# A change to a kernel

A Trainium2 kernel in raw Bass. Each change is traced through the code before it is run; then its result is given, and at the end why.

## The inputs

From the reference program:

~~~python
kernel_name = 'mk_macaron_d4_jaxref_r8_e5b5d1'
~~~

The reference program's inputs, by name, type and shape:

~~~text
L0_attn_hidden_states: float32 [1, 1024, 256]
L0_attn_Wq: float32 [128, 256]
L0_attn_Wk: float32 [32, 256]
L0_attn_Wv: float32 [32, 256]
L0_attn_Wo: float32 [256, 128]
L0_attn_v_emb0: float32 [128]
L0_attn_v_emb1: float32 [128]
L0_attn_tau: float32 []
L0_ffn_wq_gate: int32 [704, 256]
L0_ffn_s_gate: float32 [704]
L0_ffn_wq_up: int32 [704, 256]
L0_ffn_s_up: float32 [704]
L0_ffn_wq_down: int32 [256, 704]
L0_ffn_s_down: float32 [256]
L1_attn_A_log: float32 [256, 16]
L1_attn_x_proj_w: float32 [32, 256]
L1_attn_x_proj_b: float32 [32]
L1_attn_dt_proj_w: float32 [256, 256]
L1_attn_dt_proj_b: float32 [256]
L1_attn_out_proj_w: float32 [256, 256]
L1_attn_out_proj_b: float32 [256]
L1_ffn_w_router: float32 [256, 16]
L1_ffn_we1: float32 [16, 256, 128]
L1_ffn_we3: float32 [16, 256, 128]
L1_ffn_we2: float32 [16, 128, 256]
L1_ffn_ws1: float32 [256, 512]
L1_ffn_ws3: float32 [256, 512]
L1_ffn_ws2: float32 [512, 256]
L2_attn_Wq: float32 [192, 256]
L2_attn_Wk: float32 [192, 256]
L2_attn_Wv: float32 [384, 256]
L2_attn_Wb: float32 [6, 256]
L2_attn_Wa: float32 [6, 256]
L2_attn_A_log: float32 [6]
L2_attn_dt_bias: float32 [6]
L2_attn_conv_wq: float32 [192, 4]
L2_attn_conv_wk: float32 [192, 4]
L2_attn_conv_wv: float32 [384, 4]
L2_attn_Wg: float32 [384, 256]
L2_attn_norm_w: float32 [64]
L2_attn_Wo: float32 [256, 384]
L2_ffn_ln_w: float32 [256]
L2_ffn_ff_ln_w: float32 [256]
L2_ffn_wq: float32 [256, 2048]
L2_ffn_wk: float32 [256, 512]
L2_ffn_wv: float32 [256, 512]
L2_ffn_wo: float32 [2048, 256]
L2_ffn_wg: float32 [256, 16]
L2_ffn_w1: float32 [16, 256, 256]
L2_ffn_w3: float32 [16, 256, 256]
L2_ffn_w2: float32 [16, 256, 256]
L3_attn_A_l: float32 [32, 32]
L3_attn_r_l: float32 [1]
L3_attn_B_l: float32 [32, 32]
L3_attn_C_l: float32 [32, 32]
L3_ffn_Wr: float32 [256, 8]
L3_ffn_Wg: float32 [8, 256, 256]
L3_ffn_Wu: float32 [8, 256, 256]
L3_ffn_Wd: float32 [8, 256, 256]
~~~

## The kernel

This version passes the check below. Parts that the changes do not touch are left out, as marked.

~~~python
from contextlib import ExitStack
import concourse.bass as bass
import numpy as np
from concourse import mybir
F32 = mybir.dt.float32
F32R = mybir.dt.float32r
BF16 = mybir.dt.bfloat16
I32 = mybir.dt.int32
ALU = mybir.AluOpType
ACT = mybir.ActivationFunctionType
AX = mybir.AxisListType
P = 128
T = 1024
D = 256
NT = T // P
KD = D // P
HALF = 512
# ... lines 18 to 45 left out
    def sb(self, name, shape, dt=F32):
        return self.stack.enter_context(self.nc.sbuf_tensor(name + self.tag, shape, dt))
    def ps(self, name, shape):
        return self.stack.enter_context(self.nc.psum_tensor(name + self.tag, shape, F32))
    def sem(self, name):
        s = self.nc.alloc_semaphore(name + self.tag)
        self.sems.append(s)
        return s
# ... lines 54 to 91 left out
class Norm:
    def __init__(self, s, core, kind, weight=None):
# ... lines 94 to 96 left out
        self.rows = s.sb("rows", [P, NT, D]) if kind == "both" else core.xn
# ... lines 98 to 107 left out
        if weight is not None:
            self.wcol = s.sb("wcol", [P, KD])
            self.w_loaded = s.sem("norm_weight_loaded")
    def load(self, sp):
        if self.weight is not None:
            sp.dma_start(self.wcol[:], self.core.dram[self.weight]).then_inc(self.w_loaded, 16)
    def tiles(self, half):
        return slice(half * 4, half * 4 + 4)
    def dve(self, dve):
# ... lines 117 to 129 left out
        for half in range(NH):
# ... lines 131 to 140 left out
            for t in range(half * 4, half * 4 + 4, 2):
# ... lines 142 to 144 left out
                else:
                    r = int(self.kind == "both")
# ... lines 147 to 149 left out
    def act(self, act, between=lambda: None):
# ... lines 151 to 164 left out
        for half in range(NH):
            act.wait_ge(self.shift_ready, half + 1)
            for t in range(half * 4 + 1, half * 4 + 4, 2):
                r = int(self.kind == "both")
# ... lines 169 to 192 left out
def layernorm(core, kind="plain", weight=None):
# ... lines 194 to 197 left out
    with s.block() as block:
# ... lines 199 to 202 left out
        def _(dve):
            norm.dve(dve)
            for half in range(NH):
                dve.wait_ge(norm.turned, half + 1)
                if weight is None:
# ... lines 208 to 214 left out
        def _(act):
            norm.act(act)
            if weight is not None:
                act.wait_ge(norm.w_loaded, 16)
            for half in range(NH):
                act.wait_ge(norm.turned, half + 1)
                nc.scalar.activation(xnT[:, 0, half * HALF:(half + 1) * HALF], psT[:, half, 0, :], ACT.Copy,
                                     scale=norm.wcol[:, 0:1] if weight is not None else 1.0)
        if kind == "both":
# ... lines 224 to 230 left out
class Router:
    def __init__(self, s, core, name, experts, top, gain, rest=0, rest_gain=0.0):
# ... lines 233 to 247 left out
        (self.loaded, self.rounded, self.split, self.lgT_ps, self.lgT_sb, self.logits, self.rel, self.exps, self.gates, self.gT_ps, self.gT_sb,
# ... lines 249 to 263 left out
    def round_weights(self, act):
        act.wait_ge(self.loaded, 16)
        self.nc.scalar.activation(self.w[0][:], self.wr[:], ACT.Copy).then_inc(self.rounded, 1)
    def split_weights(self, dve):
        if self.rest:
            self.nc.vector.memset(self.restrow[:], self.rest_gain).then_inc(self.rest_set, 1)
        dve.wait_ge(self.rounded, 1)
# ... lines 271 to 332 left out
def norm_ffn(core, weights, chunks, gates_per_pair, routing=None, kind="plain", norm_weight=None):
# ... lines 334 to 339 left out
    W = 3 * D
# ... lines 341 to 375 left out
    def cols(half):
        return slice(half * HALF, (half + 1) * HALF)
    with s.block() as block:
# ... lines 379 to 429 left out
        def _(pe):
# ... lines 431 to 434 left out
            def up(i, u, first):
# ... lines 436 to 444 left out
                for g in range(2):
                    for n, (wp, xp, k) in enumerate(terms):
                        last = nc.tensor.matmul(psU[:, u % 2, g, :], wp[:, j, g * D + k * P:g * D + (k + 1) * P],
                                                xp[:, k, cols(half)], start=n == 0, stop=n == len(terms) - 1)
# ... lines 449 to 487 left out
        def _(act):
# ... lines 489 to 509 left out
            if norm_weight is not None:
                act.wait_ge(norm.w_loaded, 16)
            for half in range(NH):
                act.wait_ge(norm.turned, half + 1)
                for k in range(KD):
                    nc.scalar.activation(xr[0][:, k, cols(half)], psU[:, half, k, :], ACT.Copy,
                                         scale=norm.wcol[:, k:k + 1] if norm_weight is not None else 1.0).then_inc(x_round, 1)
# ... lines 517 to 551 left out
        def _(dve):
# ... lines 553 to 555 left out
            for half in range(NH):
                for k in range(KD):
                    dve.wait_ge(x_round, 2 * half + k + 1)
                    first_part = xr[0][:, k, cols(half)].bitcast(F32)
                    if norm_weight is None:
                        done = nc.vector.tensor_tensor(xr[1][:, k, cols(half)], psU[:, half, k, :], first_part, ALU.subtract)
                    else:
                        done = nc.vector.scalar_tensor_tensor(xr[1][:, k, cols(half)], psU[:, half, k, :],
# ... lines 564 to 582 left out
            def weigh(i, u, first):
# ... lines 584 to 589 left out
                nc.vector.tensor_tensor(hid[:, u % 2, :], prod[:, u, :], gate[:, j, cols(half)],
# ... lines 591 to 620 left out
def l3_attention(core):
# ... lines 622 to 628 left out
    att = s.sb("att", [P, KD, D])
# ... lines 630 to 632 left out
    psS = s.ps("psS", [P, KD, D])
# ... lines 634 to 639 left out
    with s.block() as block:
# ... lines 641 to 645 left out
        def _(pe):
# ... lines 647 to 651 left out
            for k in range(KD):
                last = nc.tensor.matmul(psS[:, k, :], uw[:, 0, k * P:(k + 1) * P], uw[:, 1, :], start=True,
# ... lines 654 to 664 left out
        def _(act):
# ... lines 666 to 668 left out
            nc.scalar.activation(att[:], psS[:], ACT.Relu).then_inc(relus, 1)
# ... lines 670 to 688 left out
def l1_scan(core):
# ... lines 690 to 725 left out
    with s.block() as block:
# ... lines 727 to 776 left out
        def _(act):
# ... lines 778 to 783 left out
            for c in range(KD):
                for half in range(NH):
                    act.wait_ge(dt_ps, 2 * c + half + 1)
                    to = slice(half * HALF, (half + 1) * HALF)
# ... lines 788 to 847 left out
                dve.wait_ge(dbx_done, u + 1)
                dve.wait_ge(da_done, u + 1)
                if u >= 2:
                    dve.wait_ge(hc_done, u - 1)
                nc.vector.tensor_tensor_scan(hs[:, c, :], whole(psP[:, c, :, :]), dbx[:, c, :], 0.0, ALU.mult,
                                             ALU.add).then_inc(scan_done, 1)
            dve.wait_ge(biased, 1)
            xb = x[:, :, :].rearrange("p (b t) d -> p b (t d)", b=4)
            for b in range(4):
                dve.wait_ge(out_ps, b + 1)
                nc.vector.tensor_tensor(xb[:, b, :], psP[:, b // 2, b % 2, :], xb[:, b, :], ALU.add)
    s.close()
class GroupAttention:
    UNITS = 4 * NT
    ORDER = (4, 3, 5, 2, 6, 1, 7, 0)
    PLACES = 10
    def __init__(self, s, nc, ident, dv, mask, hooks):
        self.nc, self.ident, self.dv, self.mask, self.hooks = nc, ident, dv, mask, hooks
        self.q = s.sb("q_parts", [P, 4, T], F32R)
        self.k = [s.sb(f"k_part{m}", [P, T], F32R) for m in range(2)]
        self.k0 = [s.sb(f"first_keys_part{m}", [P, 2 * P], F32R) for m in range(2)]
        self.v = s.sb("v_parts", [P, NT, P], F32R)
        self.p = s.sb("probs", [P, 4, T])
        self.pT = [s.sb(f"probsT_part{m}", [P, self.PLACES, 4, P], F32R) for m in range(2)]
        self.shift = s.sb("o_second", [dv, HALF])
        self.negmax = s.sb("neg_max", [P, self.UNITS])
        self.rowsum = s.sb("row_sum", [P, self.UNITS])
        self.rinv = s.sb("row_inverse", [P, self.UNITS])
        self.ident16 = s.sb("ident_bf16", [P, P], BF16)
        self.mask16 = s.sb("mask_bf16", [P, P], BF16)
        self.psS = s.ps("psS", [P, 2, 2, HALF])
        self.psT = s.ps("psT", [P, 2, HALF])
        self.psO = s.ps("psO", [P, HALF])
        (self.const16, self.scored, self.maxed, self.exped, self.inverted, self.scaled, self.valued, self.shifted,
         self.kept) = (s.sem(n) for n in (
             "bf16_constants", "scores_done", "max_done", "exp_done", "inverse_done", "probs_scaled", "pv_done",
             "o_second_done", "o_done_plus_one"))
        self.turned = [s.sem(f"transposed{b}") for b in range(2)]
        self.first = [s.sem(f"first_part{b}") for b in range(2)]
        self.emptied = [s.sem(f"second_part{b}") for b in range(2)]
        self.listed = []
        chunk = 0
        for n in range(self.UNITS):
            k = -(-self.blocks(n) // 4)
            self.listed.append(list(range(chunk, chunk + k)))
            chunk += k
        self.per_group, self.per_bank = chunk, chunk // 2
        assert chunk % 2 == 0
    def tile(self, n):
        return self.ORDER[n // 4 % NT]
    def blocks(self, n):
        return self.tile(n) + 1
    def chunks(self, n):
        return [c + self.per_group * (n // self.UNITS) for c in self.listed[n % self.UNITS]]
    def place(self, quad):
        return 0 if quad % 2 else self.PLACES - self.blocks(4 * quad)
    def constants(self, dve):
        nc = self.nc
        nc.vector.tensor_copy(self.ident16[:], self.ident[:])
        nc.vector.tensor_copy(self.mask16[:], self.mask[:]).then_inc(self.const16, 1)
        dve.sem_inc(self.kept, 1)
    def run(self, engine, groups, start, step):
        start()
        for s in range(-6, 0):
            step(0, s, False)
        with engine.Fori(0, groups - 1) as g:
            for s in range(self.UNITS):
                step(g, s, False)
        for s in range(self.UNITS):
            step(groups - 1, s, True)
    def exists(self, n, last):
        return 0 <= n and not (last and n >= self.UNITS)
    def pe(self, pe, groups):
        nc = self.nc
        def scores(g, n, last):
            if not self.exists(n, last):
                return
            self.hooks.before_scores(pe, g, n)
            if n >= 2:
                pe.wait_ge(self.exped, self.UNITS * g + n - 1)
# ... lines 928 to 933 stand in the diff
                nc.tensor.matmul(out[:, 0:w], queries, keys[0][:, b * HALF:b * HALF + w], start=True, stop=False)
# ... lines 935 to 942 stand in the diff
                return
            pe.wait_ge(self.scaled, self.UNITS * g + n + 1)
            for j, c in enumerate(self.chunks(n)):
                if c >= 2:
                    pe.wait_ge(self.emptied[c % 2], self.per_bank * g + c // 2)
                for b in range(4 * j, min(self.blocks(n), 4 * j + 4)):
                    done = nc.tensor.transpose(self.psT[:, c % 2, (b % 4) * P:(b % 4 + 1) * P],
                                               self.p[:, n % 4, b * P:(b + 1) * P], self.ident[:])
                done.then_inc(self.turned[c % 2], 1)
        def values(g, s):
            quad, r = s // 4, s % 4
            if s < 0 or r == 3:
                return
            blocks = self.blocks(s)
            lo, hi = r * blocks // 3, (r + 1) * blocks // 3
            if lo == 0 and hi > 0:
                done = self.chunks(4 * quad + 3)[-1]
                for c in (done - 1, done):
                    pe.wait_ge(self.emptied[c % 2], self.per_bank * g + c // 2 + 1)
                pe.wait_ge(self.kept, NT * g + quad + 1)
            for i in range(lo, hi):
                b = blocks - 1 - i
                self.hooks.before_values(pe, g, quad, b)
                for m in range(2):
                    last = nc.tensor.matmul(
                        self.psO[:], self.v[:, b, :],
                        self.pT[m][:, self.place(quad) + b, :, :].rearrange("p h w -> p (h w)"),
                        start=i == 0 and m == 0, stop=i == blocks - 1 and m == 1)
            if r == 2:
                last.then_inc(self.valued, 1)
        def start():
            scores(0, 0, False)
            scores(0, 1, False)
        def step(g, s, last):
            scores(g, s + 8, last)
            turn(g, s + 4, last)
            values(g, s)
            self.hooks.pe_step(pe, g, s, last)
        self.run(pe, groups, start, step)
    def act(self, act, groups):
        nc = self.nc
        def exp(g, n, last):
            if not self.exists(n, last):
                return
            act.wait_ge(self.maxed, self.UNITS * g + n + 1)
            if n >= 4:
                c = self.chunks(n - 4)[-1]
                act.wait_ge(self.turned[c % 2], self.per_bank * g + c // 2 + 1)
            w, at = self.blocks(n) * P, n % self.UNITS
            scores = self.psS[:, n % 2, :, :].rearrange("p b w -> p (b w)")
            nc.scalar.activation(self.p[:, n % 4, 0:w], scores[:, 0:w], ACT.Exp, bias=self.negmax[:, at:at + 1],
                                 accum_out=self.rowsum[:, at:at + 1]).then_inc(self.exped, 1)
        def step(g, s, last):
            if s % 4 == 3 and s > 0:
                act.wait_ge(self.valued, NT * g + s // 4 + 1)
                act.wait_ge(self.kept, NT * g + s // 4 + 1)
                nc.scalar.activation(self.shift[:], self.psO[64:64 + self.dv, :], ACT.Copy).then_inc(self.shifted, 1)
            exp(g, s + 7, last)
            n = s + 4
            if self.exists(n, last):
                for j, c in enumerate(self.chunks(n)):
                    act.wait_ge(self.turned[c % 2], self.per_bank * g + c // 2 + 1)
                    if n >= 8:
                        act.wait_ge(self.valued, NT * g + n // 4 - 1)
                    out, in_ = self.piece(0, n, j, c)
                    nc.scalar.activation(out, in_, ACT.Copy).then_inc(self.first[c % 2], 1)
            self.hooks.act_step(act, g, s, last)
        self.run(act, groups, lambda: exp(0, 0, False), step)
    def piece(self, m, n, j, c):
        b, e = 4 * j, min(self.blocks(n), 4 * j + 4)
        at = self.place(n // 4)
        return (self.pT[m][:, at + b:at + e, n % 4, :],
                self.psT[:, c % 2, 0:(e - b) * P].rearrange("p (b w) -> p b w", w=P))
    def pool(self, pool, groups):
        def step(g, s, last):
            n = s + 6
            if self.exists(n, last):
                pool.wait_ge(self.inverted, self.UNITS * g + n + 1)
                w, at = self.blocks(n) * P, n % self.UNITS
                self.nc.gpsimd.tensor_tensor(self.p[:, n % 4, 0:w], self.p[:, n % 4, 0:w],
                                             self.rinv[:, at:at + 1].to_broadcast([P, w]),
                                             ALU.mult).then_inc(self.scaled, 1)
            self.hooks.pool_step(pool, g, s, last)
        self.run(pool, groups, lambda: None, step)
    def dve(self, dve, groups):
        nc = self.nc
        def maximum(g, n, last):
            if not self.exists(n, last):
                return
            dve.wait_ge(self.scored, self.UNITS * g + n + 1)
            scores, at = self.psS[:, n % 2, :, :].rearrange("p b w -> p (b w)"), n % self.UNITS
            nc.vector.tensor_reduce(self.negmax[:, at:at + 1], scores[:, 0:self.blocks(n) * P], AX.X, ALU.max,
                                    negate=True).then_inc(self.maxed, 1)
        def start():
            maximum(0, 0, False)
            maximum(0, 1, False)
        def step(g, s, last):
            n = s + 6
            if self.exists(n, last):
                dve.wait_ge(self.exped, self.UNITS * g + n + 1)
                at = n % self.UNITS
                nc.vector.reciprocal(self.rinv[:, at:at + 1], self.rowsum[:, at:at + 1]).then_inc(self.inverted, 1)
            maximum(g, s + 8, last)
            if s % 4 == 3 and s > 0:
                dve.wait_ge(self.shifted, NT * g + s // 4 + 1)
                for half in range(2):
                    pick = lambda ap: ap.rearrange("p (k h w) -> p k h w", h=2, w=P)[:, :, half, :]
                    done = self.hooks.keep(dve, g, self.tile(s), half, pick(self.psO[0:self.dv, :]),
                                           pick(self.shift[:]))
                done.then_inc(self.kept, 1)
            n = s + 4
            if self.exists(n, last):
                for j, c in enumerate(self.chunks(n)):
                    dve.wait_ge(self.first[c % 2], self.per_bank * g + c // 2 + 1)
                    out, in_ = self.piece(1, n, j, c)
                    first, _ = self.piece(0, n, j, c)
                    nc.vector.tensor_tensor(out, in_, first.bitcast(F32), ALU.subtract).then_inc(
                        self.emptied[c % 2], 1)
# ... lines 1061 to 1066 stand in the diff
        pass
    def pe_step(self, pe, g, s, last):
        pass
    def act_step(self, act, g, s, last):
        pass
    def pool_step(self, pool, g, s, last):
        pass
    def dve_step(self, dve, g, s, last):
        pass
class Splits(Hooks):
    PIECES = ((None, 1), (None, 0), (0, 1), (1, 1), (0, 0), (1, 0))
    FIRST_KEYS = len(PIECES)
    ROUND_AT = {20: (0, 1), 21: (2,), 22: (3,), 24: (4,), 25: (5,), 26: (FIRST_KEYS,)}
    SPLIT_AT = {21: 0, 22: 2, 23: 3, 25: 4, 26: 5, 27: FIRST_KEYS}
    def setup(self, s, nc, att, v_all, dv):
        self.nc, self.att, self.v_all, self.dv = nc, att, v_all, dv
        self.rounded, self.split, self.part_split, self.k_split, self.v_round, self.v_split = (s.sem(n) for n in (
            "pieces_rounded", "pieces_split", "even_head_split", "first_keys_split", "v_rounded", "v_split"))
    def before_scores(self, pe, g, n):
        to, n = g + n // 32, n % 32
        if n == 0:
            pe.wait_ge(self.k_split, to + 1)
        if n in (0, 2, 4, 6):
            pe.wait_ge(self.split, 6 * to + 2 + n // 2)
        if n == 28:
            pe.wait_ge(self.split, 6 * to + 6)
    def before_values(self, pe, g, quad, b):
        if quad == 0 and b == self.att.blocks(0) - 1:
            pe.wait_ge(self.v_split, 2 * g + 1)
        if quad == 0 and b == 0:
            pe.wait_ge(self.v_split, 2 * g + 2)
    def split_order(self, i):
        return max(i, 1)
    def pool_split(self, pool, to, i, before):
        pool.wait_ge(self.rounded, 7 * to + i + 1)
        if i == self.FIRST_KEYS:
            pool.wait_ge(self.k_split, to + 1)
        before()
        self.split_piece(pool, to, i).then_inc(self.split, 1)
        pool.wait_ge(self.split, 6 * to + self.split_order(i))
    def round_values(self, to, blocks):
        self.nc.gpsimd.tensor_copy(self.att.v[:, blocks, 0:self.dv],
                                   self.v_all[:, blocks, bass.ds(to * self.dv, self.dv)]).then_inc(self.v_round, 1)
    def split_values(self, dve, to, part, blocks):
        dve.wait_ge(self.v_round, 2 * to + part + 1)
        self.nc.vector.tensor_tensor(self.att.v[:, blocks, 64:64 + self.dv],
                                     self.v_all[:, blocks, bass.ds(to * self.dv, self.dv)],
                                     self.att.v[:, blocks, 0:self.dv].bitcast(F32),
                                     ALU.subtract).then_inc(self.v_split, 1)
    def split_first_keys(self, dve, to):
        dve.wait_ge(self.rounded, 7 * to + 2)
        self.split_piece(dve, to, 1).then_inc(self.k_split, 1)
    def act_start(self, act):
        self.whole_ready(act, 0)
        for i in range(self.FIRST_KEYS + 1):
            self.round_piece(0, i).then_inc(self.rounded, 1)
    def pool_start(self, pool):
        self.round_values(0, slice(1, NT))
        self.round_values(0, slice(0, 1))
        for i in (0, 2, 3, 4, 5, self.FIRST_KEYS):
            self.pool_split(pool, 0, i, lambda: pool.wait_ge(self.v_round, 2))
    def dve_start(self, dve):
        self.split_values(dve, 0, 0, slice(1, NT))
        self.split_values(dve, 0, 1, slice(0, 1))
        self.split_first_keys(dve, 0)
    def act_step(self, act, g, s, last):
        if last or s not in self.ROUND_AT:
            return
        for i in self.ROUND_AT[s]:
            if i == 0:
                self.whole_ready(act, g + 1)
            act.wait_ge(self.att.scored, 32 * g + (28 if i < 4 else 32))
            self.round_piece(g + 1, i).then_inc(self.rounded, 1)
    def pool_step(self, pool, g, s, last):
        if last:
            return
        if s in self.SPLIT_AT:
            self.pool_split(pool, g + 1, self.SPLIT_AT[s], lambda: pool.wait_ge(self.att.scaled, 32 * g + s + 7))
        if s == 28:
            pool.wait_ge(self.att.valued, NT * g + 7)
            self.round_values(g + 1, slice(1, NT))
        if s == 31:
            pool.wait_ge(self.att.valued, NT * g + 8)
            self.round_values(g + 1, slice(0, 1))
    def dve_step(self, dve, g, s, last):
        if last:
            return
        if s == 21:
            self.split_first_keys(dve, g + 1)
        if s == 29:
            self.split_values(dve, g + 1, 0, slice(1, NT))
        if s == 31:
            self.split_values(dve, g + 1, 1, slice(0, 1))
class L2Hooks(Splits):
    PROJECT = (1, 3, 5, 7, 10, 13)
    OUTPUT = (4, 8, 12, 16, 20, 24, 28, 31)
    JOBS = sorted([(s, "project", u) for u, s in enumerate(PROJECT)] + [(s, "output", q) for q, s in enumerate(OUTPUT)])
    UNITS = len(PROJECT)
    SWAPPED_AT = {s + 2: u for u, s in enumerate(PROJECT)}
    ADD_AT = {s + 3: u for u, s in enumerate(PROJECT)}
    def __init__(self, core, s):
        nc = core.nc
        self.core, self.hT, self.acc = core, core.xnT, core.acc
# ... lines 1170 to 1175 stand in the diff
        self.swap = s.sb("qk_swapped", [P, 2, HALF])
        self.whole = s.sb("qk_whole", [P, 6, HALF])
        self.share = s.ps("share", [P, HALF])
        (self.wp_loaded, self.wo_loaded, self.share_ps, self.share_read, self.raw_done, self.rotated,
         self.whole_done) = (s.sem(n) for n in (
             "w_group_loaded", "w_o_loaded", "share_psum", "share_read", "raw_copied", "rotated", "qk_whole_done"))
        self.swap_loaded = [s.sem(f"swap_loaded{i}") for i in range(2)]
    def jobs_before(self, g, s, last):
        jobs = [j for j in self.JOBS if not last or j[1] == "output"]
        return self.UNITS + len(self.JOBS) * g + sum(j[0] < s for j in jobs)
    def job(self, s, last):
        for at, kind, j in self.JOBS:
# ... lines 1188 to 1193 stand in the diff
    def slot(self, u):
        which, half = self.unit(u)
        return 2 * which + half
    def project(self, u, out):
        which, half = self.unit(u)
        at, step = (KD * D, P) if which == 0 else ((which - 1) * P, D)
        for k in range(KD):
            w = at + k * step
            done = self.nc.tensor.matmul(out, self.wp[:, w:w + P], self.hT[:, k, half * HALF:(half + 1) * HALF],
                                         start=k == 0, stop=k == KD - 1)
        done.then_inc(self.share_ps, 1)
    def table(self, u, r):
        half = self.unit(u)[1]
        return self.rope[:, r, half * HALF:(half + 1) * HALF]
    def multiply(self, out, in_, u, r):
        if self.unit(u)[0] == 0:
            return self.nc.vector.tensor_tensor(out, in_, self.table(u, r), ALU.mult)
        return self.nc.vector.scalar_tensor_tensor(out, in_, 0.125, self.table(u, r), ALU.mult, ALU.mult)
    def rotate(self, dve, to, u, bank):
        if u >= 2 or not isinstance(to, int):
            dve.wait_ge(self.whole_done, self.UNITS * to + u - 1)
        dve.wait_ge(self.raw_done, self.UNITS * to + u + 1)
        self.multiply(self.rot[:, u % 2, 0, :], bank, u, 0).then_inc(self.share_read, 1)
    def rotate_swapped(self, dve, to, u):
        dve.wait_ge(self.swap_loaded[u % 2], 64 * (self.UNITS // 2 * to + u // 2 + 1))
        self.multiply(self.rot[:, u % 2, 1, :], self.swap[:, u % 2, :], u, 1).then_inc(self.rotated, 1)
    def copy_raw(self, act, to, u, bank):
        if u >= 2 or not isinstance(to, int):
            act.wait_ge(self.rotated, self.UNITS * to + u - 1)
        self.nc.scalar.activation(self.raw[:, u % 2, :], bank, ACT.Copy).then_inc(self.raw_done, 1)
    def swap_halves(self, sp, to, u):
        sp.wait_ge(self.raw_done, self.UNITS * to + u + 1)
        for b in range(4):
            rows, other = slice(32 * b, 32 * b + 32), slice(32 * (b ^ 1), 32 * (b ^ 1) + 32)
            sp.dma_start(self.swap[rows, u % 2, :], self.raw[other, u % 2, :]).then_inc(self.swap_loaded[u % 2], 16)
    def add(self, pool, to, u):
        pool.wait_ge(self.rotated, self.UNITS * to + u + 1)
        self.nc.gpsimd.tensor_tensor(self.whole[:, self.slot(u), :], self.rot[:, u % 2, 0, :], self.rot[:, u % 2, 1, :],
                                     ALU.add).then_inc(self.whole_done, 1)
    def whole_ready(self, act, to):
        act.wait_ge(self.whole_done, 6 * to + 6)
    def key_parts(self, i):
        if i == self.FIRST_KEYS:
            return self.att.k0[0][:], self.att.k0[1][:], self.whole[:, 0, 0:2 * P]
        half = self.PIECES[i][1]
        cols = slice(half * HALF, (half + 1) * HALF)
        return self.att.k[0][:, cols], self.att.k[1][:, cols], self.whole[:, half, :]
    def is_keys(self, i):
        return i == self.FIRST_KEYS or self.PIECES[i][0] is None
    def round_piece(self, to, i):
        if self.is_keys(i):
            first, _, whole = self.key_parts(i)
            return self.nc.scalar.activation(first, whole, ACT.Copy)
        pair, half = self.PIECES[i]
        cols = slice(half * HALF, (half + 1) * HALF)
        for m in range(2):
            rows = slice(64 * m, 64 * m + 64)
            done = self.nc.scalar.activation(self.att.q[rows, 2 * pair + m, cols],
                                             self.whole[rows, 2 + 2 * pair + half, :], ACT.Copy)
        return done
    def split_piece(self, engine, to, i):
        if self.is_keys(i):
            first, second, whole = self.key_parts(i)
            e = self.nc.vector if i == 1 else self.nc.gpsimd
            return e.tensor_tensor(second, whole, first.bitcast(F32), ALU.subtract)
        pair, half = self.PIECES[i]
        cols = slice(half * HALF, (half + 1) * HALF)
        for m in range(2):
            rows, other = slice(64 * m, 64 * m + 64), slice(64 - 64 * m, 128 - 64 * m)
            if m:
                engine.wait_ge(self.part_split, 4 * to + 2 * (1 - half) + pair + 1)
            done = self.nc.gpsimd.tensor_tensor(self.att.q[other, 2 * pair + m, cols],
                                                self.whole[rows, 2 + 2 * pair + half, :],
                                                self.att.q[rows, 2 * pair + m, cols].bitcast(F32), ALU.subtract)
            if m == 0:
                done.then_inc(self.part_split, 1)
        return done
    def keep(self, dve, g, tile, half, first, second):
        if half == 0:
            q = GroupAttention.ORDER.index(tile)
# ... lines 1274 to 1287 left out
    def pe_step(self, pe, g, s, last):
        if -6 <= s < -1:
            self.project_values(pe, s + 9)
        if s == -1:
            pe.wait_ge(self.v_sb, NT)
        kind, j = self.job(s, last)
        if kind is None or s < 0:
            return
        pe.wait_ge(self.share_read, self.jobs_before(g, s, last))
        if kind == "project":
            if j == 0:
                pe.wait_ge(self.wp_loaded, 16 * g + 32)
            self.project(j, self.share[:])
            return
        if j == 0:
            pe.wait_ge(self.wo_loaded, 16 * g + 16)
        pe.wait_ge(self.att.kept, NT * g + j + 2)
        for k in range(KD):
            done = self.nc.tensor.matmul(self.share[:, 0:D], self.oT[:, k, :], self.wo[:, k, :], start=k == 0,
                                         stop=k == KD - 1)
        done.then_inc(self.share_ps, 1)
    def act_step(self, act, g, s, last):
        super().act_step(act, g, s, last)
        if -6 <= s < -1:
            self.copy_values(act, s + 9)
        kind, u = self.job(s, last)
        if kind == "project" and s >= 0:
            act.wait_ge(self.share_ps, self.jobs_before(g, s, last) + 1)
            self.copy_raw(act, g + 1, u, self.share[:])
    def pool_step(self, pool, g, s, last):
        if s in self.ADD_AT and not last:
            self.add(pool, g + 1, self.ADD_AT[s])
        super().pool_step(pool, g, s, last)
        if s == -2:
            pool.wait_ge(self.v_sb, NT)
            self.round_values(0, slice(1, NT))
            self.round_values(0, slice(0, 1))
    def dve_step(self, dve, g, s, last):
        super().dve_step(dve, g, s, last)
        self.last = last
        if s == -1:
            self.split_values(dve, 0, 0, slice(1, NT))
            self.split_values(dve, 0, 1, slice(0, 1))
        if s in self.SWAPPED_AT and not last:
            self.rotate_swapped(dve, g + 1, self.SWAPPED_AT[s])
        kind, j = self.job(s, last)
        if kind is None or s < 0:
            return
        if kind == "project":
            self.rotate(dve, g + 1, j, self.share[:])
            return
        dve.wait_ge(self.share_ps, self.jobs_before(g, s, last) + 1)
        t = GroupAttention.ORDER[j]
        self.nc.vector.tensor_tensor(self.acc[:, t, :], self.share[:, 0:D], self.acc[:, t, :],
                                     ALU.add).then_inc(self.share_read, 1)
def l2_attention(core):
    nc, s = core.nc, Stage(core)
    x, hT, acc, ident = core.x, core.xnT, core.acc, core.ident
    G, DV = 8, 64
    norm = Norm(s, core, "both", "l2_ln_w")
    att_mask = s.sb("causal_mask", [P, P])
    hooks = L2Hooks(core, s)
    att = GroupAttention(s, nc, ident, DV, att_mask, hooks)
    wv = s.sb("w_v", [P, KD, G * DV])
    v_all = s.sb("v_all", [P, NT, G * DV])
    hooks.setup(s, nc, att, v_all, DV)
    psS = att.psS
    mask_loaded, rope_loaded, wv_loaded, v_ps, v_sb = (s.sem(n) for n in (
        "mask_loaded", "rope_loaded", "w_v_loaded", "v_psum", "v_sbuf"))
    even_ready, odd_ready = s.sem("hT_even_ready"), s.sem("hT_odd_ready")
    hooks.late_banks, hooks.wv, hooks.v_ps, hooks.v_sb = (hooks.share[:], att.psO[:]), wv, v_ps, v_sb
    unit_banks = [psS[:, u // 2, u % 2, :] for u in range(4)] + list(hooks.late_banks)
    with s.block() as block:
        @block.sync
        def _(sp):
            def load(to, tile, name, sem):
                sp.dma_start(tile[:], core.dram[name][to]).then_inc(sem, 16)
            norm.load(sp)
            load(0, hooks.wp, "l2_wgroup", hooks.wp_loaded)
            sp.dma_start(hooks.rope[:], core.dram["l2_rope"]).then_inc(rope_loaded, 16)
            sp.dma_start(att_mask[:], core.dram["l2_mask"]).then_inc(mask_loaded, 16)
            sp.dma_start(wv[:], core.dram["l2_wv"]).then_inc(wv_loaded, 16)
            load(0, hooks.wo, "l2_wo", hooks.wo_loaded)
# ... lines 1371 to 1386 stand in the diff
            for u in range(3):
                hooks.add(pool, 0, u)
            hooks.pool_split(pool, 0, 0, lambda: None)
            hooks.add(pool, 0, 3)
            hooks.pool_split(pool, 0, 2, lambda: pool.wait_ge(hooks.whole_done, 4))
            for u in (4, 5):
                hooks.add(pool, 0, u)
            for i in (3, 4, 5, hooks.FIRST_KEYS):
                hooks.pool_split(pool, 0, i, lambda: pool.wait_ge(hooks.whole_done, 6))
            att.pool(pool, G)
        @block.tensor
        def _(pe):
            norm.pe(pe, lambda half, k: psS[:, half, k, :])
            pe.wait_ge(hooks.wp_loaded, 16)
            for u in range(hooks.UNITS):
                if u == 0:
                    pe.wait_ge(even_ready, NH)
                    pe.wait_ge(odd_ready, NH)
                hooks.project(u, unit_banks[u])
            pe.wait_ge(wv_loaded, 16)
            for t in range(3):
                hooks.project_values(pe, t)
            pe.wait_ge(att.const16, 1)
            att.pe(pe, G)
        @block.scalar
        def _(act):
            def raw(u):
                act.wait_ge(hooks.share_ps, u + 1)
                hooks.copy_raw(act, 0, u, unit_banks[u])
            def round_piece(i):
                act.wait_ge(hooks.whole_done, min(i, hooks.UNITS - 1) + 1)
                hooks.round_piece(0, i).then_inc(hooks.rounded, 1)
            norm.act(act)
            act.wait_ge(norm.w_loaded, 16)
            for half in range(NH):
                act.wait_ge(norm.turned, half + 1)
                nc.scalar.activation(hT[:, 0, half * HALF:(half + 1) * HALF], psS[:, half, 0, :], ACT.Copy,
                                     scale=norm.wcol[:, 0:1]).then_inc(even_ready, 1)
            for u in range(4):
                raw(u)
            round_piece(0)
            raw(4)
            round_piece(1)
            raw(5)
            round_piece(2)
            for t in range(3):
                hooks.copy_values(act, t)
                round_piece(3 + t)
            round_piece(hooks.FIRST_KEYS)
            att.act(act, G)
        @block.vector
        def _(dve):
            norm.dve(dve)
            dve.wait_ge(norm.w_loaded, 16)
            for half in range(NH):
                dve.wait_ge(norm.turned, half + 1)
                nc.vector.tensor_scalar(hT[:, 1, half * HALF:(half + 1) * HALF], psS[:, half, 1, :],
                                        norm.wcol[:, 1:2], None, ALU.mult).then_inc(odd_ready, 1)
            dve.wait_ge(mask_loaded, 16)
            att.constants(dve)
            dve.wait_ge(rope_loaded, 16)
            for u in range(hooks.UNITS):
                hooks.rotate(dve, 0, u, unit_banks[u])
                if u:
                    hooks.rotate_swapped(dve, 0, u - 1)
            hooks.split_first_keys(dve, 0)
            hooks.rotate_swapped(dve, 0, hooks.UNITS - 1)
            att.dve(dve, G)
            dve.wait_ge(hooks.share_read, hooks.jobs_before(G - 1, T, True))
            nc.vector.scalar_tensor_tensor(x[:].rearrange("p t d -> p (t d)"), acc[:].rearrange("p t d -> p (t d)"),
                                           0.5, x[:].rearrange("p t d -> p (t d)"), ALU.mult, ALU.add)
    s.close()
class L0Hooks(Splits):
    def __init__(self, core, s, rows):
        self.qs = s.sb("q_whole", [P, 4, T])
        self.ks = s.sb("k_whole", [P, T])
        self.oG = s.sb("o_group", [rows, 4, T])
        self.q_loaded = [s.sem(f"q_loaded{i}") for i in range(8)]
        self.k_loaded = [s.sem(f"k_loaded{i}") for i in range(2)]
        self.stored = s.sem("o_stored_plus_one")
    def whole_ready(self, act, to):
        for sem in self.k_loaded + self.q_loaded:
            act.wait_ge(sem, 16 * to + 16)
    def parts(self, i):
# ... lines 1471 to 1473 left out
        cols = slice(half * HALF, (half + 1) * HALF)
        if pair is None:
            return self.att.k[0][:, cols], self.att.k[1][:, cols], self.ks[:, cols]
        heads = slice(2 * pair, 2 * pair + 2)
        return self.att.q[:, heads, cols], self.att.q[64:P, heads, cols], self.qs[:, heads, cols]
# ... lines 1479 to 1481 left out
    def split_piece(self, engine, to, i):
        first, second, whole = self.parts(i)
        if i < self.FIRST_KEYS and self.PIECES[i][0] is not None:
# ... lines 1485 to 1492 left out
def l0_attention(core):
    nc, s = core.nc, Stage(core)
    x, xnT, ident = core.x, core.xnT, core.ident
    G, NB, W, H = 4, 8, 4, 16
    HN = H * NB
    KV = G * NB
    att_mask = s.sb("causal_mask", [P, P])
    F = NB * W
    hooks = L0Hooks(core, s, NB)
    att = GroupAttention(s, nc, ident, NB, att_mask, hooks)
# ... lines 1503 to 1519 left out
    psS = att.psS
# ... lines 1521 to 1536 left out
    with s.block() as block:
        @block.sync
        def _(sp):
# ... lines 1540 to 1555 left out
            for w in range(W):
                late = W - 1 - w
                sp.dma_start(k_rows[w, :, late:T], kT[:, 0:T - late]).then_inc(k_stored[w], 16)
            sp.wait_ge(q_scaled, 1)
            for w in range(W):
                late = W - 1 - w
                sp.dma_start(q_rows[w, :, late:T], qT[:, 0:T - late]).then_inc(q_stored[w], 16)
# ... lines 1563 to 1581 left out
            with sp.Fori(0, G - 1) as g:
# ... lines 1583 to 1587 left out
            store(G - 1)
            sp.wait_ge(stored, 16 * G + 16)
            sp.dma_start(oT[:], core.o_rows.rearrange("h p t -> (h p) t")).then_inc(oT_loaded, 16)
        @block.gpsimd
        def _(pool):
# ... lines 1593 to 1600 left out
            att.pool(pool, G)
        @block.tensor
        def _(pe):
            pe.wait_ge(ld["l0_wk"], 16)
            for half in range(NH):
                for k in range(KD):
                    last = nc.tensor.matmul(psS[0:KV, 0, half, :], wk[:, k, :],
# ... lines 1608 to 1610 left out
            for half in range(NH):
                for k in range(KD):
                    last = nc.tensor.matmul(psS[:, 1, half, :], wq[:, k, :],
# ... lines 1614 to 1625 left out
            att.pe(pe, G)
            pe.wait_ge(mixed, 4)
            pe.wait_ge(ld["l0_wo"], 16)
            for b in range(4):
                for t in (2 * b, 2 * b + 1):
                    last = nc.tensor.matmul(psS[:, b // 2, b % 2, (t % 2) * D:(t % 2 + 1) * D],
# ... lines 1632 to 1634 left out
        def _(act):
            act.wait_ge(itau_ready, 1)
            for half in range(NH):
                act.wait_ge(k_ps, half + 1)
                nc.scalar.activation(kT[:, half * HALF:(half + 1) * HALF], psS[0:KV, 0, half, :], ACT.Tanh,
                                     scale=itau[0:KV, 0:1]).then_inc(k_tanh, 1)
            for half in range(NH):
                act.wait_ge(q_ps, half + 1)
                nc.scalar.activation(qT[:, half * HALF:(half + 1) * HALF], psS[:, 1, half, :], ACT.Tanh,
# ... lines 1644 to 1655 left out
            att.act(act, G)
        @block.vector
        def _(dve):
# ... lines 1659 to 1669 left out
            att.dve(dve, G)
# ... lines 1671 to 1681 left out
            for b in range(4):
                dve.wait_ge(out_ps, b + 1)
                nc.vector.tensor_tensor(xb[:, b, :], psS[:, b // 2, b % 2, :], xb[:, b, :], ALU.add)
    s.close()
class Delta:
    H, DK, DV = 6, 32, 64
# ... lines 1688 to 1691 left out
    def __init__(self, core):
        self.memory = s = Stage(core)
        H = self.H
# ... lines 1695 to 1702 left out
def l2_delta_inputs(core, d):
    nc, s = core.nc, Stage(core)
    xnT, ident = core.xnT, core.ident
    H, DK, CT = d.H, d.DK, d.CT
# ... lines 1707 to 1875 left out
def l2_delta_chunks(core, d):
    nc, s = core.nc, Stage(core)
    ident = core.ident
    H, DK, DV, QK = d.H, d.DK, d.DV, d.QK
# ... lines 1880 to 1918 left out
    with s.block() as block:
# ... lines 1920 to 1956 left out
        def _(pe):
            with pe.Fori(0, NT // 2) as i:
# ... lines 1959 to 1980 left out
                for b in range(B):
                    pe.wait_ge(d_exp, B * i + b + 1)
                    for j, (e, h) in enumerate(systems(b)):
                        to = slice(j * P, (j + 1) * P)
# ... lines 1985 to 1993 left out
                for k in range(LEVELS):
# ... lines 1995 to 2004 left out
                    for b in range(B):
                        pe.wait_ge(b_sb, B * LEVELS * i + B * k + b + 1)
                        for j in range(4):
                            to = slice(j * P, (j + 1) * P)
# ... lines 2009 to 2014 left out
                for e in range(2):
# ... lines 2016 to 2031 left out
                    for h in range(H):
                        b, j = place(e, h)
                        to = slice(h * DV, (h + 1) * DV)
# ... lines 2035 to 2132 left out
def l2_delta_output(core, d):
    nc, s = core.nc, Stage(core)
    x, xnT, ident = core.x, core.xnT, core.ident
    H, DV, V = d.H, d.DV, d.V
# ... lines 2137 to 2224 left out
        def sb(name, shape):
            return stack.enter_context(nc.sbuf_tensor(name, shape, F32))
# ... lines 2227 to 2279 left out
def layouts(a):
# ... lines 2281 to 2307 left out
    cols = lambda w: by_partition(w).transpose(1, 0, 2)
    groups = []
    for g in range(8):
        wq, wk = a["L2_ffn_wq"][:, g * D:(g + 1) * D], a["L2_ffn_wk"][:, g * 64:(g + 1) * 64]
        wk = np.concatenate([wk, wk], axis=1)
        groups.append(np.concatenate([c for w in (wq, wk) for c in cols(w)], axis=1))
# ... lines 2314 to 2357 left out
~~~

## The check

Each version is built for the chip and then run in the instruction-level simulator with its race detector on. The run must end, and the outputs must be finite and agree with the reference within bounds. A version can fail by a data race, a semaphore race, a deadlock, NaN or inf, wrong values, a read of memory that it has not written, or a refusal by the build. The simulator fills memory that was never written with NaN and refuses most reads of bytes that still belong to an earlier tile. The race detector takes semaphore waits and drains, with what follows from them, as order. Queue order serves between TensorE's matmuls and transposes, except in the row-tile case below; on another engine it does not order a compute instruction's write after an earlier compute instruction's read, whatever the distance. It also counts as data races, when nothing orders them, two engines on one PSUM bank and 32-partition quadrant, reads included; two matmuls from different row tiles of one tiling mode into one bank and quadrant; and two Pool instructions in which different Q7 cores both read or both write the same 16 partitions, the cores being counted from each operand's start partition. A wait on an engine's compute instruction covers its earlier compute instructions. Most reads of SBUF or PSUM bytes last written under another tensor's name are refused, padding included.

## Change 1, to the kernel above

~~~diff
--- before.py
+++ after.py
@@ -928,6 +928,7 @@
             qt, head = self.tile(n), n % 4
             queries = self.q[:, head, qt * P:(qt + 1) * P]
             keys = self.k0 if qt == 0 else self.k
+            both = self.hooks.both_halves(head, qt) if qt >= 4 else None
             for b in range(qt // 4 + 1):
                 out = self.psS[:, n % 2, b, :]
                 w = min(max((qt + 1) * P - b * HALF, 2 * P), HALF)
@@ -935,8 +936,14 @@
                 if b == qt // 4:
                     diagonal = out[:, qt % 4 * P:(qt % 4 + 1) * P]
                     nc.tensor.matmul(diagonal, self.ident16[:], self.mask16[:], start=False, stop=False)
-                done = nc.tensor.matmul(out[:, 0:w], queries, keys[1][:, b * HALF:b * HALF + w],
-                                        start=False, stop=True)
+                if both is None:
+                    done = nc.tensor.matmul(out[:, 0:w], queries, keys[1][:, b * HALF:b * HALF + w],
+                                            start=False, stop=True)
+            if both is not None:
+                for b in range(2):
+                    w = min(max((qt + 1) * P - b * HALF, 2 * P), HALF)
+                    done = nc.tensor.matmul(self.psS[:, n % 2, b, 0:w], both[b],
+                                            keys[1][64 * b:64 * b + 64, b * HALF:b * HALF + w], start=False, stop=True)
             done.then_inc(self.scored, 1)
         def turn(g, n, last):
             if not self.exists(n, last):
@@ -1061,6 +1068,8 @@
             self.hooks.dve_step(dve, g, s, last)
         self.run(dve, groups, start, step)
 class Hooks:
+    def both_halves(self, head, qt):
+        return None
     def before_scores(self, pe, g, n):
         pass
     def before_values(self, pe, g, quad, b):
@@ -1170,6 +1179,8 @@
         self.rope = s.sb("rope", [P, 2, T])
         self.wp = s.sb("w_group", [P, KD * (D + P)])
         self.wo = s.sb("w_o_group", [P, KD, D])
+        self.again = s.sb("late_queries_again", [P, 2, HALF], F32R)
+        self.again_loaded = s.sem("late_queries_again_loaded")
         self.oT = s.sb("oT", [P, KD, P])
         self.rot = s.sb("rotated", [P, 2, 2, HALF])
         self.raw = s.sb("qk_raw", [P, 2, HALF])
@@ -1188,6 +1199,24 @@
             if at == s and not (last and kind == "project"):
                 return kind, j
         return None, None
+    def both_halves(self, head, qt):
+        cols = slice(qt * P, (qt + 1) * P)
+        late = slice(qt * P - HALF, (qt + 1) * P - HALF)
+        own = slice(64 * (head % 2), 64 * (head % 2) + 64)
+        other = slice(64 - own.start, 128 - own.start)
+        halves = [self.att.q[own, head, cols], self.again[other, head // 2, late]]
+        return halves[::-1] if head % 2 else halves
+    def repeat_queries(self, sp, to):
+        sp.wait_ge(self.rounded, 7 * to + 4)
+        for head in range(4):
+            own = slice(64 * (head % 2), 64 * (head % 2) + 64)
+            other = slice(64 - own.start, 128 - own.start)
+            sp.dma_start(self.again[other, head // 2, :].bitcast(F32),
+                         self.att.q[own, head, HALF:T].bitcast(F32)).then_inc(self.again_loaded, 16)
+    def before_scores(self, pe, g, n):
+        super().before_scores(pe, g, n)
+        if n % 32 == 0:
+            pe.wait_ge(self.again_loaded, 64 * (g + n // 32) + 64)
     def unit(self, u):
         pair, half = self.PIECES[u]
         return 0 if pair is None else pair + 1, half
@@ -1371,16 +1400,19 @@
             for u in range(hooks.UNITS):
                 hooks.swap_halves(sp, 0, u)
             load(1, hooks.wp, "l2_wgroup", hooks.wp_loaded)
+            hooks.repeat_queries(sp, 0)
             with sp.Fori(0, G - 2) as g:
                 for u in range(hooks.UNITS):
                     hooks.swap_halves(sp, g + 1, u)
                 load(g + 2, hooks.wp, "l2_wgroup", hooks.wp_loaded)
                 sp.wait_ge(hooks.share_ps, hooks.jobs_before(g + 1, 0, False))
                 load(g + 1, hooks.wo, "l2_wo", hooks.wo_loaded)
+                hooks.repeat_queries(sp, g + 1)
             for u in range(hooks.UNITS):
                 hooks.swap_halves(sp, G - 1, u)
             sp.wait_ge(hooks.share_ps, hooks.jobs_before(G - 1, 0, True))
             load(G - 1, hooks.wo, "l2_wo", hooks.wo_loaded)
+            hooks.repeat_queries(sp, G - 1)
         @block.gpsimd
         def _(pool):
             norm.pool(pool)
~~~

### Trace

1. The hunks in diff order.
- `scores`: `both` is set for `qt >= 4`.
- `scores`: with `both`, the keys[1] product for each b becomes a 64-row matmul after the b loop, into `psS[:, n % 2, b, 0:w]`.
- `Hooks.both_halves` returns None.
- `L2Hooks.__init__`: new SBUF `again` [P, 2, 512] F32R and semaphore `again_loaded`.
- New `both_halves`, `repeat_queries` (four DMAs, +16 each) and `before_scores` (a wait on `again_loaded`).
- SP program: `repeat_queries(sp, 0)` after the second wp load, `repeat_queries(sp, g + 1)` at the end of the Fori body, and `repeat_queries(sp, G - 1)` at the end.

2. Are the operands aligned by partition? For head 0, own = 0:64 and other = 64:128, so halves = [q[0:64], again[64:128]]. For head 1 the list is reversed: [again[0:64], q[64:128]]. Keys are `keys[1][64 * b:64 * b + 64, ...]`, so both operands start at 0 for b = 0 and at 64 for b = 1. Each contraction has 64 rows on both sides. The Trainium skill (TensorE page) wants operand start partitions at 0/32/64/96, and these qualify. `again[..., late]` for qt = 7 is 384:512, inside 512.

3. Are the values kept? Own rows of q hold the rounded query (`round_piece`), and other rows hold its remainder (`split_piece`). `layouts` concatenates wk with itself, so both key halves hold the same head's key. The old product was (q1+q2)·k2 and the new one is q1·k2. The dropped term is remainder times remainder, which is second order. For b = 0 the lower key rows are used and for b = 1 the upper ones, which are equal copies. No large value change appears.

4. Do the row tiles collide in PSUM? Unit n writes bank (n%2, 0) from row tile 0 and bank (n%2, 1) from row tile 64. Each `[P, HALF]` fp32 slice is a 2 KiB bank, so the two 64-row tiles never share a bank. For unit n+2 the same tile meets the same bank, behind `pe.wait_ge(self.exped, ...)`. The keys[0] product is a 128-row matmul, another tiling mode, and it starts the group with `start=True`; the stop matmul follows in issue order, and matmuls complete in program order by the TensorE page. `done` is now the b = 1 matmul, the last one issued, so `scored` covers both.

5. Is `again` written before it is read? `repeat_queries(0)` waits `rounded >= 4`, which means pieces 0 to 3. PIECES[2] = (0, 1) and PIECES[3] = (1, 1) are the late half of both pairs, so all four heads' own rows are written. The four DMAs cover 64 rows each: heads 0 and 2 fill 64:128 and heads 1 and 3 fill 0:64, for indices 0 and 1. PE waits at n = 0 for 64, the full sum. Closed for group 0.

6. Is `again` overwritten too early? The last late tile in ORDER is 7 at index 6, units 24 to 27. ACT rounds pieces 0 to 3 of g+1 only after `scored >= 32g + 28`, and SP waits `rounded >= 7(g+1) + 4`. Thus unit 27's reads are behind the new DMAs. The DMA source is q[own]; pool's split writes q[other]. ACT's next rewrite of q[own] waits for scores that themselves come after the `again_loaded` wait. Both closed.

7. SP's first part: can `repeat_queries(0)` be reached? Before it stand `swap_halves(sp, 0, u)` for six u, each needing `raw_done`, then a plain load. ACT reaches `round_piece(3)` after `copy_values(act, 0)`, fed by PE's `project_values` issued before `att.pe`. PE blocks on `again_loaded` only in `att.pe`, so group 0 starts.

8. Middle trip: when does PE need the second set? In Fori trip g = 0, `step` calls `scores(g, s + 8, last)` first. At s = 24, n = 32, and the hook executes `pe.wait_ge(self.again_loaded, 64 * (g + n // 32) + 64)`, that is 64·1 + 64 = 128. The group 0 DMAs give 64. The other 64 must come from `repeat_queries(sp, 1)` in SP's g = 0 trip.

9. What stands before that call on SP? The trip has the six swaps for group 1, the wp load, then `sp.wait_ge(hooks.share_ps, hooks.jobs_before(g + 1, 0, False))`, the wo load, and only then `repeat_queries(sp, g + 1)`. `jobs_before(1, 0, False)` = UNITS + len(JOBS)·1 + 0 = 6 + 14 = 20. Every job has at >= 1, so the sum for s = 0 is zero.

10. How high can `share_ps` be when PE stands at s = 24? The prologue's six `project` calls give 6. In group 0 the projects at 1, 3, 5, 7, 10, 13 add 6. Outputs at 4, 8, 12, 16, 20 add 5. The total is 17. The output at s = 24 is issued in `self.hooks.pe_step`, after `scores` in the same step, so it is still behind the blocked wait. The outputs at 24, 28 and 31 are the missing three: 17 + 3 = 20.

11. Can anything else raise `share_ps`? The printed increments are in `project` and in the output branch of `pe_step`, both on PE. The body of `project_values` is left out, but it has its own `v_ps` semaphore. ACT's raw waits and `dve.wait_ge(self.share_ps, self.jobs_before(g, s, last) + 1)` count exactly six prologue increments and one per job, so value projections are not part of this count.

12. The cycle is therefore: PE at s = 24 waits `again_loaded >= 128`. SP waits `share_ps >= 20` before issuing those DMAs. `share_ps` reaches 20 only after PE's output at s = 31. No other engine increments either semaphore. This holds on every schedule. In the old code SP's late wait harmed nothing, because wo(g+1) is needed only at s = 4 of the next group.

13. Does the rounding side matter too? ACT's ROUND_AT {20, 21, 22} gives pieces 0 to 3 by s = 22 once scored reaches 28. Units 0 to 27 are scored by s = 19, so `rounded >= 11` is reachable before PE's s = 24. The obstacle is only SP's earlier wait.

14. Space: `again` adds 4 KiB per partition. Named buffers come to roughly 196 KiB with the core's tiles assumed, but the Norm scratch and core allocations are in left-out lines, so the total cannot be formed. A refusal is possible but nothing printed shows one.

15. Weighing: partition layout, values, banks and the reuse order of `again` all close. The certain fault is the circular wait in group 0, step 24, between PE's `again_loaded >= 128` and SP's `share_ps >= 20`. A space refusal is only a remote alternative. The forecast is that the run stops in a deadlock.

Verdict before the run: it deadlocks (chance of passing: 3 in 100).

### Result

The version deadlocked.

~~~text
DeadlockException: Deadlock detected!
simulate(): machine quiescent with 7 timeline(s) still parked — deadlock:
  Core 0: PE waits for SP, SP waits for PE.
  The program has branches, so an instruction said to be still to come may never run.
  Core 0: PE is stuck at I-9262 (RegisterAlu, just before kernel.py:935): late_queries_again_loaded_10 (Sem230) is 64 and must be >= 128. SP I-8126 (DMACopy, kernel.py:1214) would add 16, but comes 3 instructions after I-23030, where SP is stuck; 7 more instructions would add to it.
  Core 0: SP is stuck at I-23030 (FusedRegOps, just before kernel.py:1393): share_psum_10 (Sem233) is 17 and must be >= 20. PE I-8752 (Matmult, kernel.py:1231) adds 1 on each pass of its loop, and PE is stuck in that loop at I-9262; 21 more instructions would add to it.
  Core 0: PL is stuck at I-8408 (TensorTensor, kernel.py:1029): inverse_done_10 (Sem244) is 31 and must be >= 32. DVE I-10793 (Reciprocal, kernel.py:1051) adds 1 on each pass of its loop, and DVE is stuck in that loop at I-11183; 57 more instructions would add to it.
  Core 0: DVE is stuck at I-11183 (TensorReduce, kernel.py:1041): scores_done_10 (Sem241) is 32 and must be >= 33. PE I-8694 (Matmult, kernel.py:945) adds 1 on each pass of its loop, and PE is stuck in that loop at I-9262; 55 more instructions would add to it.
  Core 0: ACT is stuck at I-10348 (EventSemaphore, just before kernel.py:1015): transposed0_10 (Sem249) is 22 and must be >= 23. PE I-8706 (Matmult, kernel.py:956) adds 1 on each pass of its loop, and PE is stuck in that loop at I-9262;
~~~

## Trying a fix

Step 12 found the fault. PE I-9262 holds `late_queries_again_loaded` at 64 of 128, and SP I-23030 holds `share_psum` at 17 of 20. A repair can issue SP's query copies before that `share_ps` wait, which only the `wo` load needs; the tail after the Fori repeats the slip.

~~~diff
--- before.py
+++ after.py
@@ -1406,12 +1406,12 @@
                     hooks.swap_halves(sp, g + 1, u)
                 load(g + 2, hooks.wp, "l2_wgroup", hooks.wp_loaded)
+                hooks.repeat_queries(sp, g + 1)
                 sp.wait_ge(hooks.share_ps, hooks.jobs_before(g + 1, 0, False))
                 load(g + 1, hooks.wo, "l2_wo", hooks.wo_loaded)
-                hooks.repeat_queries(sp, g + 1)
             for u in range(hooks.UNITS):
                 hooks.swap_halves(sp, G - 1, u)
+            hooks.repeat_queries(sp, G - 1)
             sp.wait_ge(hooks.share_ps, hooks.jobs_before(G - 1, 0, True))
             load(G - 1, hooks.wo, "l2_wo", hooks.wo_loaded)
-            hooks.repeat_queries(sp, G - 1)
         @block.gpsimd
         def _(pool):
~~~

The copies now need only `rounded` at 7(g+1)+4, which ACT reaches by s = 22, before PE's wait at s = 24. The `wo` load keeps its guard and is needed only at s = 4 of the next group. The eight calls total 512, the last count PE awaits. No space is added. The remaining risk is a race between the 64-row matmuls and the 128-row ones, or a fault in later groups that the deadlock hid; a pass is likelier. Chance of passing: 87 in 100.

The patched version passed the check.

The pass confirms that the patch cures the circular wait; the patched version was not run on a chip. Nothing of the change is given up: the late-query copies and 64-row products remain. The `wo` load keeps its guard and now also follows the wait on `rounded`, which ACT can meet earlier in the group. Both moves ran together, so the need for the tail's move rests on the code, not on a separate run. The copies need more than `rounded`: they also stand behind the six `swap_halves` calls of the same group, whose `raw_done` waits ACT meets by s = 13.

## Why change 1 failed

The deciding rule comes from the code: one engine's program waits in order, so two engines deadlock when each one's increments lie behind the other's wait. A chip would hang too: the Trainium skill's page on hangs names unsatisfiable semaphore waits as a cause.

Before the change, the `wo` load and the later trips' swaps and `wp` loads stood behind SP's `share_ps` wait, and PE needed none of them before it gave the awaited increments.

The trace in hindsight. The forecast of a deadlock was right. Steps 8 to 12 decided it, and their counts are those of the message. Step 11 relied on the left-out body of `project_values`; the value at which the message shows SP's semaphore agrees that it adds nothing to `share_ps`. Step 6 words one order backwards: its waits put the new DMAs after unit 27's reads, not the reads behind the DMAs. Step 14's space total rested on left-out allocations; the patched version has the same `again` buffer and passed, so the space doubt is settled. Step 3's equal key copies rest partly on left-out rope tables; the patched version keeps the same operands and agrees within bounds.

To carry over. When a change adds an increment on one engine and a wait for it on another, list every wait ahead of that increment in its engine's program. Check that none of them needs, directly or through a third engine, an increment that comes only after the new wait. Count work that is issued ahead at its real place, such as scores issued eight steps ahead into the next group.
